# Cross-attention unit pipeline: exp weight split scheduled apart from the scores, and per-head restacking of the Q/K operands

A Trainium2 kernel in raw Bass, reviewed for correctness before it was run.

## The reference

~~~python
import numpy as np
import jax
import jax.numpy as jnp
def _softmax(x, axis=-1):
    return jax.nn.softmax(x, axis=axis)
def _gelu(x):
    return jax.nn.gelu(x, approximate=True)
def _silu(x):
    return jax.nn.silu(x)
def _sigmoid(x):
    return jax.nn.sigmoid(x)
def _layernorm(x, axis=-1, eps=1e-05):
    m = jnp.mean(x, axis=axis, keepdims=True)
    v = jnp.var(x, axis=axis, keepdims=True)
    return (x - m) / jnp.sqrt(v + eps)
def _scatter_add(tgt, idx, src, axis=0):
    return tgt.at[idx].add(src)
def _segment_sum(src, seg, n):
    return jax.ops.segment_sum(src, seg, n)
kernel_name = 'mk_xattn_ffn_d1_seqx_r4_11aa29'
def setup_inputs(seed: int=0):
    np.random.seed(seed)
    _w = jnp.asarray
    def _rec_inputs():
        import jax
        import jax.numpy as jnp
        _rk = jax.random.key(seed)
        x = 2.818e-05 + 1 * jax.random.normal(jax.random.fold_in(_rk, 1), (8, 512, 256), jnp.float32)
        _lenS = 512 - jax.random.randint(jax.random.fold_in(_rk, 7), (8,), 0, max(1, 512 // 4) + 1, jnp.int32)
        _lenS2 = 512 - jax.random.randint(jax.random.fold_in(_rk, 8), (8,), 0, max(1, 512 // 4) + 1, jnp.int32)
        _ctx_2048P = jax.random.normal(jax.random.fold_in(_rk, 11), (8, 16, 512), jnp.float32)
        _ctx_2048c = jax.random.dirichlet(jax.random.fold_in(_rk, 511), 0.3 * jnp.ones((16,), jnp.float32), (8, 512))
        _ctx_2048t = jnp.einsum('bsk,bkd->bsd', _ctx_2048c, _ctx_2048P)
        _ctx_2048t = _ctx_2048t * jax.lax.rsqrt(jnp.mean(jnp.square(_ctx_2048t)) + 1e-12) * 0.953939
        ctx_2048 = -0.000125008 + 0.999885 * (_ctx_2048t + 0.3 * jax.random.normal(jax.random.fold_in(_rk, 611), (8, 512, 512), jnp.float32))
        _validS = jnp.arange(512)[None, :] < _lenS[:, None]
        _validS2 = jnp.arange(512)[None, :] < _lenS2[:, None]
        _causal = jnp.tril(jnp.ones((512, 512), dtype=bool))
        mask_BxS2_fk1 = jnp.where(jnp.broadcast_to(_validS2[:, :], (8, 512)), 1.0, 0.0).astype(jnp.float32)
        return (x, ctx_2048, mask_BxS2_fk1)
    x, ctx_2048, mask_BxS2_fk1 = _rec_inputs()
    def _L0_xattn_setup():
        import jax, jax.numpy as jnp
        import numpy as np
        B, S, T = (32, 128, 128)
        SRC_SIZE, TGT_SIZE, OUT_SIZE, NUM_HEAD = (512, 256, 256, 8)
        HEAD_DIM = OUT_SIZE // NUM_HEAD
        key = jax.random.key(seed)
        ks = jax.random.split(key, 12)
        src = jax.random.normal(ks[0], (B, S, SRC_SIZE), dtype=jnp.float32)
        tgt = jax.random.normal(ks[1], (B, T, TGT_SIZE), dtype=jnp.float32)
        src_mask = (jax.random.uniform(ks[2], (B, S)) > 0.3).astype(jnp.float32)
        src_mask = src_mask.at[:, 0].set(1.0)
        tgt_mask = (jax.random.uniform(ks[3], (B, T)) > 0.3).astype(jnp.float32)
        tgt_mask = tgt_mask.at[:, 0].set(1.0)
        def lin(k, out_f, in_f):
            return jax.random.normal(k, (out_f, in_f), dtype=jnp.float32) / np.sqrt(in_f)
        W_src = lin(ks[4], 2 * OUT_SIZE, SRC_SIZE)
        b_src = jnp.zeros((2 * OUT_SIZE,), jnp.float32)
        W_tgt = lin(ks[5], OUT_SIZE, TGT_SIZE)
        b_tgt = jnp.zeros((OUT_SIZE,), jnp.float32)
        W_out = lin(ks[6], OUT_SIZE, OUT_SIZE + TGT_SIZE)
        b_out = jnp.zeros((OUT_SIZE,), jnp.float32)
        return {'src': src, 'tgt': tgt, 'src_mask': src_mask, 'tgt_mask': tgt_mask, 'W_src': W_src, 'b_src': b_src, 'W_tgt': W_tgt, 'b_tgt': b_tgt, 'W_out': W_out, 'b_out': b_out}
    _L0_xattn_all = _L0_xattn_setup()
    _L0_xattn_in = {k: v for k, v in _L0_xattn_all.items() if k in ('W_src', 'b_src', 'W_tgt', 'b_tgt', 'W_out', 'b_out')}
    del _L0_xattn_all
    def _L0_ffn_setup():
        import jax, jax.numpy as jnp
        import numpy as np
        B, L, D = (4, 256, 256)
        E, H, K = (16, 128, 8)
        EPS = 1e-12
        def _l2norm(v, axis=-1):
            n = jnp.sqrt(jnp.sum(v * v, axis=axis, keepdims=True))
            return v / jnp.maximum(n, EPS)
        if __name__ == '__main__':
            out = reference(**setup_inputs())
            print(out.shape)
        key = jax.random.key(seed)
        ks = jax.random.split(key, 8)
        s = lambda fan_in: 1.0 / np.sqrt(fan_in)
        return {'x': jax.random.normal(ks[0], (B, L, D), jnp.float32), 'gate_w': jax.random.normal(ks[1], (E, D), jnp.float32) * s(D), 'w_gate': jax.random.normal(ks[2], (E, D, H), jnp.float32) * s(D), 'w_up': jax.random.normal(ks[3], (E, D, H), jnp.float32) * s(D), 'w_down': jax.random.normal(ks[4], (E, H, D), jnp.float32) * s(H), 'sw_gate': jax.random.normal(ks[5], (D, H), jnp.float32) * s(D), 'sw_up': jax.random.normal(ks[6], (D, H), jnp.float32) * s(D), 'sw_down': jax.random.normal(ks[7], (H, D), jnp.float32) * s(H)}
    _L0_ffn_all = _L0_ffn_setup()
    _L0_ffn_in = {k: v for k, v in _L0_ffn_all.items() if k in ('gate_w', 'w_gate', 'w_up', 'w_down', 'sw_gate', 'sw_up', 'sw_down')}
    del _L0_ffn_all
    return {'x': x, 'ctx_2048': ctx_2048, 'mask_BxS2_fk1': mask_BxS2_fk1, 'L0_xattn_W_src': _L0_xattn_in['W_src'], 'L0_xattn_b_src': _L0_xattn_in['b_src'], 'L0_xattn_W_tgt': _L0_xattn_in['W_tgt'], 'L0_xattn_b_tgt': _L0_xattn_in['b_tgt'], 'L0_xattn_W_out': _L0_xattn_in['W_out'], 'L0_xattn_b_out': _L0_xattn_in['b_out'], 'L0_ffn_gate_w': _L0_ffn_in['gate_w'], 'L0_ffn_w_gate': _L0_ffn_in['w_gate'], 'L0_ffn_w_up': _L0_ffn_in['w_up'], 'L0_ffn_w_down': _L0_ffn_in['w_down'], 'L0_ffn_sw_gate': _L0_ffn_in['sw_gate'], 'L0_ffn_sw_up': _L0_ffn_in['sw_up'], 'L0_ffn_sw_down': _L0_ffn_in['sw_down']}
def reference(x, ctx_2048, mask_BxS2_fk1, L0_xattn_W_src, L0_xattn_b_src, L0_xattn_W_tgt, L0_xattn_b_tgt, L0_xattn_W_out, L0_xattn_b_out, L0_ffn_gate_w, L0_ffn_w_gate, L0_ffn_w_up, L0_ffn_w_down, L0_ffn_sw_gate, L0_ffn_sw_up, L0_ffn_sw_down):
    import jax
    import jax.numpy as jnp
    def _L0_xattn_ref(src, tgt, src_mask, tgt_mask, W_src, b_src, W_tgt, b_tgt, W_out, b_out):
        import jax, jax.numpy as jnp
        import numpy as np
        B, S, T = (32, 128, 128)
        SRC_SIZE, TGT_SIZE, OUT_SIZE, NUM_HEAD = (512, 256, 256, 8)
        HEAD_DIM = OUT_SIZE // NUM_HEAD
        b, s, _ = src.shape
        t = tgt.shape[1]
        src_trans = jnp.einsum('bsf,of->bso', src, W_src) + b_src
        tgt_trans = jnp.einsum('btf,of->bto', tgt, W_tgt) + b_tgt
        src_trans = src_trans * src_mask[:, :, None]
        tgt_trans = tgt_trans * tgt_mask[:, :, None]
        src_key, src_val = jnp.split(src_trans, 2, axis=2)
        k = src_key.reshape(b, s, NUM_HEAD, HEAD_DIM)
        v = src_val.reshape(b, s, NUM_HEAD, HEAD_DIM)
        q = tgt_trans.reshape(b, t, NUM_HEAD, HEAD_DIM)
        scores = jnp.einsum('bthd,bshd->bhts', q, k) / np.sqrt(HEAD_DIM)
        scores = jnp.where(src_mask[:, None, None, :] == 0, -jnp.inf, scores)
        attn = jax.nn.softmax(scores, axis=-1)
        tgt_update = jnp.einsum('bhts,bshd->bthd', attn, v).reshape(b, t, OUT_SIZE)
        cat_tgt = jnp.concatenate([tgt, tgt_update], axis=2)
        return jnp.einsum('btf,of->bto', cat_tgt, W_out) + b_out
    def _L0_ffn_ref(x, gate_w, w_gate, w_up, w_down, sw_gate, sw_up, sw_down):
        import jax, jax.numpy as jnp
        import numpy as np
        B, L, D = (4, 256, 256)
        E, H, K = (16, 128, 8)
        EPS = 1e-12
        def _l2norm(v, axis=-1):
            n = jnp.sqrt(jnp.sum(v * v, axis=axis, keepdims=True))
            return v / jnp.maximum(n, EPS)
        if __name__ == '__main__':
            out = reference(**setup_inputs())
            print(out.shape)
        b, l, d = x.shape
        xf = x.reshape(-1, d)
        logits = _l2norm(xf) @ _l2norm(gate_w).T
        scores = jax.nn.sigmoid(logits)
        topk_scores, topk_idx = jax.lax.top_k(scores, K)
        topk_w = topk_scores / jnp.sum(topk_scores, axis=-1, keepdims=True)
        combine = jnp.sum(jax.nn.one_hot(topk_idx, E, dtype=xf.dtype) * topk_w[..., None], axis=1)
        g = jnp.einsum('nd,edh->neh', xf, w_gate)
        u = jnp.einsum('nd,edh->neh', xf, w_up)
        y = jnp.einsum('neh,ehd->ned', jax.nn.silu(g) * u, w_down)
        routed = jnp.einsum('ned,ne->nd', y, combine)
        shared = jax.nn.silu(xf @ sw_gate) * (xf @ sw_up) @ sw_down
        return (routed + shared).reshape(b, l, d)
    x = x + _L0_xattn_ref(ctx_2048, _layernorm(x, axis=-1), mask_BxS2_fk1, mask_BxS2_fk1, L0_xattn_W_src, L0_xattn_b_src, L0_xattn_W_tgt, L0_xattn_b_tgt, L0_xattn_W_out, L0_xattn_b_out)
    x = x + _L0_ffn_ref(_layernorm(x, axis=-1), L0_ffn_gate_w, L0_ffn_w_gate, L0_ffn_w_up, L0_ffn_w_down, L0_ffn_sw_gate, L0_ffn_sw_up, L0_ffn_sw_down)
    return x
_drawn_inputs = setup_inputs
def setup_inputs(seed=0):
    import zlib
    import numpy as np
    out = dict(_drawn_inputs(seed))
    spreads = {'L0_xattn_b_src': (0.0, 0.1), 'L0_xattn_b_tgt': (0.0, 0.457), 'L0_xattn_b_out': (0.0, 0.1)}
    factors = {}
    for name, (base, spread) in spreads.items():
        noise = np.random.default_rng([zlib.crc32(name.encode()), seed]).standard_normal(out[name].shape)
        drawn = base * np.exp(spread * noise) if base else spread * noise
        out[name] = jnp.asarray(drawn.astype(out[name].dtype))
    for name, factor in factors.items():
        out[name] = (out[name] * factor).astype(out[name].dtype)
    return out
~~~

## The kernel before

This version failed with a data race:

~~~text
RaceCondition: Single-core race (core 0)
WRITE(e_h) without proper synchronization with prior op READ(e_h) which is PE instruction #149, but this WRITE is only synchronized with PE instructions through #148.
Prior Instruction I-1374 :  PE Matmult wait:S[e_lo]>=1 out=[dt.float32@ps3_set:[[512, 66], [1, 512]]] in=[dt.float32r@e_h_set:[[2048, 128], [1, 512]], dt.float32r@v_buf_set:[[4224, 128], [1, 66]]] start_tensor_calc=True stop_tensor_calc=False tile_size=(128, 128) tile_position=(0, 0) 
Current Instruction I-7969 : ACT Activation wait:S[exp]>=3 out=[dt.float32r@e_h_set:[[2048, 128], [1, 1024]]] in=[dt.float32@e_buf_set:[[2048, 128], [1, 1024]], 0, 1, 0] func=ActivationFunctionType.Copy  update:S[e_hi]++1
~~~

~~~python
from contextlib import ExitStack
import concourse.bass as bass
from concourse import mybir
F32 = mybir.dt.float32
F32R = mybir.dt.float32r
I32 = mybir.dt.int32
ALU = mybir.AluOpType
ACT = mybir.ActivationFunctionType
AX = mybir.AxisListType
B, S, D, F = 8, 512, 256, 512
HEADS, HD = 8, 32
E, H = 16, 128
NG = 2 * B
LN_EPS = 1e-5
L2_EPS = 1e-12
MASKED = -1e30
RSQRT_SEED = 0x5F3759DF
class Line:
    def __init__(self):
        self.todo = []
        self.seen = {}
    def wait(self, tok):
        sem, value = tok
        if self.seen.get(sem, 0) < value:
            self.seen[sem] = value
            self.todo.append((None, sem, value))
class Banks:
    def __init__(self, banks):
        self.banks = banks
        self.free = [()] * len(banks)
        self.at = 0
    def take(self):
        i = self.at
        self.at = (i + 1) % len(self.banks)
        free, self.free[i] = self.free[i], None
        assert free is not None, "a bank is taken before it is given back"
        return i, self.banks[i], list(free)
    def give(self, i, *toks):
        self.free[i] = toks
def build(nc, x, ctxT, mask, maskc, WsT, bs_k, bs_v, WtT, bt, WoT, bo, gate, wg, wu, wd, ident, out):
    cscr = nc.dram_tensor("combine_scratch", (B, E, S), F32, kind="Internal").ap()
    with ExitStack() as top:
        lines = {n: Line() for n in ("pe", "act", "dve", "pool", "sp")}
        sems, counts, pool_last = {}, {}, []
        def sem(name):
            if name not in sems:
                sems[name] = top.enter_context(nc.semaphore(name))
                counts[name] = 0
            return sems[name]
        def op(eng, name, fn, after=()):
            for t in after:
                lines[eng].wait(t)
            sem(name)
            if eng == "pool":
                for t in pool_last:
                    lines[eng].wait(t)
                pool_last[:] = [(name, counts[name] + 1)]
            counts[name] += 1
            lines[eng].todo.append((fn, name, 1))
            return name, counts[name]
        def quiet(eng, fn, after=()):
            for t in after:
                lines[eng].wait(t)
            lines[eng].todo.append((fn, None, 0))
        def dma(name, dst, src, after=(), eng="sp"):
            for t in after:
                lines[eng].wait(t)
            sem(name)
            counts[name] += 16
            dst, src = (a.bitcast(F32) if a.dtype == F32R else a for a in (dst, src))
            lines[eng].todo.append((lambda e: e.dma_start(dst, src), name, 16))
            return name, counts[name]
        def pe(name, fn, after=()):
            return op("pe", name, fn, after)
        def mms(name, out_ap, terms, after=(), start=True, stop=True):
            tok = None
            for n, (lhsT, rhs) in enumerate(terms):
                fn = (lambda l, r, s, z: lambda e: e.matmul(out_ap, l, r, start=s, stop=z))(
                    lhsT, rhs, start and n == 0, stop and n == len(terms) - 1)
                if n == len(terms) - 1:
                    tok = op("pe", name, fn, after if n == 0 else ())
                else:
                    quiet("pe", fn, after if n == 0 else ())
            return tok
        def turns(name, parts, idt, after=()):
            tok = None
            for n, (dst, src) in enumerate(parts):
                k = src.shape[0]
                fn = (lambda d, s, k: lambda e: e.transpose(d, s, idt[0:k, 0:k]))(dst, src, k)
                if n == len(parts) - 1:
                    tok = op("pe", name, fn, after if n == 0 else ())
                else:
                    quiet("pe", fn, after if n == 0 else ())
            return tok
        def act(name, dst, src, func=ACT.Copy, after=(), **kw):
            return op("act", name, lambda e: e.activation(dst, src, func, **kw), after)
        def tt(name, dst, a, b, o, after=(), eng="dve"):
            return op(eng, name, lambda e: e.tensor_tensor(dst, a, b, o), after)
        def ts(name, dst, a, s1, s2, o1, o2=None, after=(), eng="dve"):
            if o2 is None:
                return op(eng, name, lambda e: e.tensor_scalar(dst, a, s1, None, o1), after)
            return op(eng, name, lambda e: e.tensor_scalar(dst, a, s1, s2, o1, o2), after)
        def stt(name, dst, a, s, b, o1, o2, after=(), eng="dve"):
            return op(eng, name, lambda e: e.scalar_tensor_tensor(out=dst, in0=a, scalar=s, in1=b, op0=o1, op1=o2),
                      after)
        def hi3(ah, al, bh, bl):
            return [(ah, bh), (ah, bl), (al, bh)]
        def f32(ap):
            return ap.bitcast(F32)
        P = [top.enter_context(nc.psum_tensor(f"ps{i}", [128, 512], F32)) for i in range(4)]
        STP = [top.enter_context(nc.psum_tensor(f"pst{i}", [128, 2, 512], F32)) for i in range(2)]
        ring = Banks([p[:, :] for p in P[0:3]])
        o_ring = Banks([P[3][:, :]])
        def maker(stack):
            return lambda name, shape, dt=F32: stack.enter_context(nc.sbuf_tensor(name, shape, dt))
        sb = maker(top)
        ID = sb("ident_sb", [128, 128])
        X1 = sb("x1", [128, 4 * B, D])
        GTh, GTl = sb("gth", [128, 2, E], F32R), sb("gtl", [128, 2, E], F32R)
        small = {(tag, n): sb(f"rs_{n}_{tag}", shape) for n in "ab"
                 for tag, shape in (("1", [128, 4]), ("2", [128, 4]), ("n", [128, 4]), ("g", [E, 1]))}
        def rsqrt(tag, v, y, shape, after):
            sl = tuple(slice(None) for _ in shape)
            a, b = small[tag, "a"][sl], small[tag, "b"][sl]
            n = f"rsqrt_{tag}"
            t = ts(n, a.bitcast(I32), v.bitcast(I32), 1, None, ALU.arith_shift_right, after=after)
            t = ts(n, y.bitcast(I32), a.bitcast(I32), -1, RSQRT_SEED, ALU.mult, ALU.add, after=[t])
            for _ in range(4):
                t = stt(n, a, y, -0.5, y, ALU.mult, ALU.mult, after=[t])
                t = tt(n, b, a, v, ALU.mult, after=[t])
                t = stt(n, y, b, 1.5, y, ALU.add, ALU.mult, after=[t])
            return t
        def norm_stats(tag, src, st, mv, after):
            t = None
            for i in range(4):
                t = op("dve", f"bn_{tag}", (lambda i: lambda e: e.bn_stats(st[:, i, :], src[:, i, :]))(i), after)
            for i in range(4):
                t = op("dve", f"bn_{tag}", (lambda i: lambda e: e.bn_aggr(mv[:, i, :], st[:, i, :]))(i), [t])
            return t
        t_id = dma("ld_ident", ID[:, :], ident)
        p1 = ExitStack()
        s1 = maker(p1)
        CR = s1("ctx_raw", [128, 4, S])
        CH, CL = s1("ctx_h", [128, 4, S], F32R), s1("ctx_l", [128, 4, S], F32R)
        WSh, WSl = s1("wsrc_h", [128, 4, 512], F32R), s1("wsrc_l", [128, 4, 512], F32R)
        WTh, WTl = s1("wtgt_h", [128, 2, D], F32R), s1("wtgt_l", [128, 2, D], F32R)
        WOh, WOl = s1("wout_h", [128, 4, D], F32R), s1("wout_l", [128, 4, D], F32R)
        QS, KS = s1("q_stack", [128, 2, 4, S], F32R), s1("k_stack", [128, 2, 4, S], F32R)
        VB = s1("v_buf", [128, 2, 4, HEADS, 66], F32R)
        NE = 2
        EB = s1("e_buf", [128, 2, 2, S])
        EH, EL = s1("e_h", [128, NE, 2, S], F32R), s1("e_l", [128, NE, 2, S], F32R)
        FB = s1("f_buf", [128, 2, S])
        PH = {n: s1(f"{n}_h", [128, S], F32R) for n in "qk"}
        PL = {n: s1(f"{n}_l", [128, S], F32R) for n in "qk"}
        XTh, XTl = s1("xt_h", [128, 2, S], F32R), s1("xt_l", [128, 2, S], F32R)
        XN = s1("xn", [128, 4, D])
        UB = s1("u_buf", [128, 4, D])
        MB = s1("mask_rows", [128, 2, S])
        BV, BO = s1("bv_rows", [128, D]), s1("bo_rows", [128, D])
        BK, BT, MC = s1("bk", [128, 2]), s1("bt", [128, 2]), s1("mask_cols", [128, 4 * B])
        OS = s1("o_sb", [97, 2, S])
        MR = OS[96:97, :, :].bitcast(F32R)
        MX = s1("mx", [128, 2, 4, 4])
        NM = s1("nm", [4, S], F32R)
        ST1, MV1, RS1 = s1("st1", [128, 4, 6]), s1("mv1", [128, 4, 2]), s1("rs1", [128, 4])
        VE1 = s1("ve1", [128, 4])
        TU, RU = s1("tu", [128, 4, HD]), s1("ru", [128, 4, 1])
        GW, GS = s1("gate_sb", [E, D]), OS[0:E, 0, 0:D]
        GN, GR = s1("gate_n", [E, 1]), s1("gate_r", [E, 1])
        def rows(ap, n):
            return ap.rearrange("(a n) -> a n", a=1).to_broadcast([128, n])
        t_ctx = {}
        def load_ctx(b, after=()):
            t_ctx[b] = dma("ld_ctx", CR[:, :, :], ctxT[:, b * S:(b + 1) * S].rearrange("(k p) s -> p k s", p=128),
                           after)
        t_x, t_mb = {}, {}
        def load_x(b):
            t_x[b] = dma(f"ld_x{b % 2}", X1[:, 4 * b:4 * b + 4, :],
                         x[b * S:(b + 1) * S, :].rearrange("(t p) d -> p t d", p=128))
        def load_mask(b, after=()):
            t_mb[b] = dma(f"ld_mask{b % 2}", MB[:, b % 2, :],
                          mask[b:b + 1, :].to_broadcast([128, S]), after)
        load_x(0)
        wt_raw = EB[:, 0, :, :].rearrange("p a b -> p (a b)")
        t_wt = dma("ld_wt", wt_raw[:, 0:512].rearrange("p (k o) -> p k o", k=2), WtT.rearrange("(k p) o -> p k o", p=128))
        t_small = [dma("ld_small", BT[:, :], bt), dma("ld_small", BK[:, :], bs_k), dma("ld_small", MC[:, :], maskc),
                   dma("ld_small", BV[:, :], rows(bs_v, D)), dma("ld_small", BO[:, :], rows(bo, D)),
                   dma("ld_small", GW[:, :], gate)][-1]
        load_mask(0)
        load_ctx(0)
        ws_raw = f32(QS[:, 0, :, :])
        t_ws = dma("ld_ws", FB[:, :, :].rearrange("p a b -> p (a b)")[:, 0:1024].rearrange("p (k o) -> p k o", k=2),
                   WsT[0:256, :].rearrange("(k p) o -> p k o", p=128))
        ws2 = XN[:, :, :].rearrange("p t d -> p (t d)")
        t_ws2 = dma("ld_ws2", UB[:, :, :].rearrange("p t d -> p (t d)").rearrange("p (k o) -> p k o", k=2),
                    WsT[256:512, :].rearrange("(k p) o -> p k o", p=128))
        wo_raw = EB[:, 1, :, :].rearrange("p a b -> p (a b)")
        t_wo = dma("ld_wo", wo_raw.rearrange("p (k o) -> p k o", k=4), WoT.rearrange("(k p) o -> p k o", p=128))
        load_x(1)
        load_mask(1)
        def split(name, raw, h, l, after, lo_eng="dve"):
            t = act(f"{name}_hi", h, raw, after=after)
            return tt(f"{name}_lo", l, raw, f32(h), ALU.subtract, after=[t], eng=lo_eng)
        t_k = [op("pool", "ones", lambda e: e.memset(f32(QS[96:98, :, :, :]), 1.0)),
               op("pool", "ones", lambda e: e.memset(f32(KS[96:98, :, :, :]), 1.0)),
               op("pool", "ones", lambda e: e.memset(f32(VB[:, :, :, :, 64:66]), 1.0))][-1]
        xn_tok, xt_tok, xt_read, sub = {}, {}, {}, {}
        def prep_x(b, after=()):
            xs = X1[:, 4 * b:4 * b + 4, :]
            t = norm_stats("1", xs, ST1, MV1, [t_x[b], *after])
            t = ts("ve1", VE1[:, :], MV1[:, :, 1], LN_EPS, None, ALU.add, after=[t])
            t = rsqrt("1", VE1[:, :], RS1[:, :], [128, 4], [t])
            for i in range(4):
                t = ts("xn", XN[:, i, :], xs[:, i, :], MV1[:, i, 0:1], RS1[:, i:i + 1], ALU.subtract, ALU.mult,
                       after=[t, *xt_read.get(b - 1, ())])
            xn_tok[b] = t
            bo4 = BO[:, :].rearrange("p (a d) -> p a d", a=1).to_broadcast([128, 4, D])
            sub[b] = tt("x_bo", xs, xs, bo4, ALU.add, after=[t, t_small], eng="pool")
        def turn_x(b):
            toks = []
            for j in range(2):
                i, bank, free = ring.take()
                t = turns("xt", [(bank[:, 128 * q:128 * q + 128], XN[:, q, 128 * j:128 * j + 128]) for q in range(4)],
                          ID, [xn_tok[b], t_id, *free])
                if j == 1:
                    xt_read[b] = [t]
                t1 = act("xt_hi", XTh[:, j, :], bank, after=[t, *y0_tok.get(b - 1, ()), *uo_tok.get(b - 2, ())])
                t2 = tt("xt_lo", XTl[:, j, :], bank, f32(XTh[:, j, :]), ALU.subtract, after=[t1])
                ring.give(i, t2)
                toks.append(t2)
            xt_tok[b] = toks
        ctx_tok, ctx_read = {}, {}
        def split_ctx(b):
            t = None
            for k in range(0, 4, 2):
                t1 = act("ctx_hi", CH[:, k:k + 2, :], CR[:, k:k + 2, :], after=[t_ctx[b], *ctx_read.get(b - 1, ())])
                t = tt("ctx_lo", CL[:, k:k + 2, :], CR[:, k:k + 2, :], f32(CH[:, k:k + 2, :]), ALU.subtract, after=[t1])
            ctx_tok[b] = t
            if b + 1 < B:
                load_ctx(b + 1, [t])
        f_read = {0: (), 1: ()}
        stk_tok, stk_last = {}, {}
        st_done, m_done = {}, {}
        def project(g, which):
            b, j = divmod(g, 2)
            o = slice(128 * j, 128 * j + 128)
            i, bank, free = ring.take()
            if which == "q":
                terms = [z for k in range(2) for z in hi3(WTh[:, k, o], WTl[:, k, o], XTh[:, k, :], XTl[:, k, :])]
                t = mms("q_proj", bank, terms, [*xt_tok[b], t_wtl, *free])
                bias, fb = BT[:, j:j + 1], 0
                if j == 1:
                    q_read[b] = [t]
            else:
                terms = [z for k in range(4) for z in hi3(WSh[:, k, o], WSl[:, k, o], CH[:, k, :], CL[:, k, :])]
                t = mms("k_proj", bank, terms, [ctx_tok[b], t_wsl, *free])
                bias, fb = BK[:, j:j + 1], 1
                if j == 1:
                    ctx_read[b] = [t]
            t = stt(f"{which}_f", FB[:, fb, :], bank, bias, MB[:, b % 2, :], ALU.add, ALU.mult,
                    after=[t, t_mb[b], t_small, *f_read[fb]])
            ring.give(i, t)
            t1 = act(f"{which}_hi", PH[which][:, :], FB[:, fb, :], after=[t, *stk_last.get(g - 1, ())])
            t2 = tt(f"{which}_lo", PL[which][:, :], FB[:, fb, :], f32(PH[which][:, :]), ALU.subtract, after=[t1])
            f_read[fb] = (t2,)
            return t2
        mr_tok = {}
        def mask_bias(b):
            mr_tok[b] = ts("mask_bias", MR[:, b % 2, :], MB[96:97, b % 2, :], 0.0, MASKED, ALU.is_equal, ALU.mult,
                           after=[t_mb[b], *stk_last.get(2 * b - 3, ())])
        def stack(g, tq, tk):
            b, z = g // 2, g % 2
            last = []
            for h in range(4):
                r = slice(32 * h, 32 * h + 32)
                n = f"stack{z}{h}"
                w = [tq, tk, t_k, mr_tok[b], *st_done.get((g - 2, h), ())]
                dma(n, QS[0:32, z, h, :], PH["q"][r, :], w)
                dma(n, QS[32:64, z, h, :], PL["q"][r, :])
                dma(n, QS[64:96, z, h, :], PH["q"][r, :])
                dma(n, KS[0:32, z, h, :], PH["k"][r, :])
                dma(n, KS[32:64, z, h, :], PH["k"][r, :])
                dma(n, KS[64:96, z, h, :], PL["k"][r, :])
                stk_tok[g, h] = dma(n, KS[96:97, z, h, :], MR[:, b % 2, :])
                last.append(stk_tok[g, h])
            stk_last[g] = last
        v_tok, av_last = {}, {}
        vt_read = [()]
        def values(b, half):
            i, bank, free = ring.take()
            for n in range(2):
                tok = slice(128 * (2 * half + n), 128 * (2 * half + n) + 128)
                terms = [(l, r) for k in range(4) for r, l in
                         hi3(WSh[:, k, 256:512], WSl[:, k, 256:512], CH[:, k, tok], CL[:, k, tok])]
                t = mms("v_proj", bank[:, 256 * n:256 * n + 256], terms, [ctx_tok[b], t_wsl, *free])
            if half == 1:
                ctx_read[b] = [*ctx_read.get(b, ()), t]
            vt = FB[:, 0, :].rearrange("p (n d) -> p n d", n=2)
            bv = BV[:, :].rearrange("p (a d) -> p a d", a=1).to_broadcast([128, 2, D])
            t = tt("v_f", vt, bank.rearrange("p (n d) -> p n d", n=2), bv, ALU.add, after=[t, t_small, *f_read[0]])
            ring.give(i, t)
            for n in range(2):
                k = 2 * half + n
                v = VB[:, b % 2, k, :, :]
                m = MC[:, 4 * b + k:4 * b + k + 1]
                src = vt[:, n, :].rearrange("p (h d) -> p h d", h=HEADS)
                t1 = act("v_hi", v[:, :, 0:32], src, after=[t, t_k, *av_last.get(b - 2, ())], scale=m)
                t2 = stt("v_lo", v[:, :, 32:64], src, m, f32(v[:, :, 0:32]), ALU.mult, ALU.subtract, after=[t1])
            f_read[0] = (t2,)
            v_tok[b] = t2
        y0_tok, uo_tok, q_read = {}, {}, {}
        def add_out(name, b, half, kk, hi, lo, after):
            i, bank, free = ring.take()
            for n in range(2):
                tok = slice(128 * (2 * half + n), 128 * (2 * half + n) + 128)
                terms = [z for k in range(2) for z in
                         hi3(hi[:, k, tok], lo[:, k, tok], WOh[:, kk + k, :], WOl[:, kk + k, :])]
                t = mms(name, bank[:, 256 * n:256 * n + 256], terms, [*after, t_wol, *free])
            xs = X1[:, 4 * b + 2 * half:4 * b + 2 * half + 2, :]
            sub[b] = tt(f"{name}_add", xs, bank.rearrange("p (n d) -> p n d", n=2), xs, ALU.add, after=[t, sub[b]])
            ring.give(i, sub[b])
            return t
        def y0(b, half):
            t = add_out("y0", b, half, 0, XTh, XTl, xt_tok[b])
            if half == 1:
                y0_tok[b] = [t]
        nm_tok, mx_read = {}, {}
        mx_tok = {}
        def maxes(g, h):
            z = g % 2
            t = None
            for q in range(4):
                i, bank, free = ring.take()
                t = mms("s_max", bank, [(QS[0:97, z, h, 128 * q:128 * q + 128], KS[0:97, z, h, :])],
                        [stk_tok[g, h], *free])
                t2 = op("dve", "max", (lambda bank, q: lambda e: e.tensor_reduce(
                    MX[:, z, q, h:h + 1], bank, AX.X, ALU.max))(bank, q), [t, *mx_read.get(g - 2, ())])
                ring.give(i, t2)
            mx_tok[g] = t2
        def shift(g):
            z = g % 2
            i, bank, free = ring.take()
            t = turns("mx_t", [(bank[0:4, 128 * q:128 * q + 128], MX[:, z, q, :]) for q in range(4)], ID,
                      [mx_tok[g], t_id, *free])
            mx_read[g] = [t]
            t = act("nm", NM[:, :], bank[0:4, :], after=[t, *nm_tok.get(g - 1, ())], scale=-1.0)
            ring.give(i, t)
            for h in range(4):
                tk = dma(f"ld_nm{z}", QS[97:98, z, h, :], NM[h:h + 1, :], [t])
            nm_tok[g] = [tk]
        units = [(g, h, u) for g in range(NG) for h in range(4) for u in range(2)]
        ex_tok, lo_tok, hi_tok, av_tok, st_tok = {}, {}, {}, {}, {}
        def scores(n):
            g, h, u = units[n]
            z = g % 2
            ps = STP[n % 2]
            for i in range(2):
                k = 2 * u + i
                t = mms("s_t", ps[:, i, :], [(KS[0:98, z, h, 128 * k:128 * k + 128], QS[0:98, z, h, :])],
                        [stk_tok[g, h], *nm_tok[g], *ex_tok.get(n - 2, ())])
            if u == 1:
                st_done[g, h] = [t]
            e = EB[:, n % 2, :, :]
            t = act("exp", e, ps[:, :, :], ACT.Exp, after=[t, *lo_tok.get(n - 2, (t_wol,))], scale=HD ** -0.5)
            ex_tok[n] = [t]
            t = act("e_hi", EH[:, n % NE, :, :], e, after=[t, *av_tok.get(n - NE, ())])
            lo_tok[n] = [tt("e_lo", EL[:, n % NE, :, :], e, f32(EH[:, n % NE, :, :]), ALU.subtract, after=[t],
                            eng="pool")]
        o_bank = [None]
        os_read = {}
        u_tok, u_read = {}, {}
        def attend(n):
            g, h, u = units[n]
            b = g // 2
            hh = 4 * (g % 2) + h
            if u == 0:
                o_bank[0] = o_ring.take()
            i, bank, free = o_bank[0]
            terms = []
            for k in range(2):
                v = VB[:, b % 2, 2 * u + k, hh, :]
                terms += [(v, EH[:, n % NE, k, :]), (v, EL[:, n % NE, k, :])]
            t = mms("av", bank[0:66, :], terms, [v_tok[b], *lo_tok[n], *free], start=u == 0, stop=u == 1)
            av_tok[n] = [t]
            if u == 0:
                return
            if h == 3 and g % 2 == 1:
                av_last[b] = [t]
            w = (n // 2) % 2
            t = act("o_sb", OS[0:66, w, :], bank[0:66, :], after=[t, *os_read.get(n // 2 - 2, ())])
            o_ring.give(i, t)
            late.append(lambda: finish(n, t))
        late = []
        def finish(n, t):
            g, h, _ = units[n]
            b = g // 2
            hh = 4 * (g % 2) + h
            w = (n // 2) % 2
            i, bank, free = ring.take()
            o = bank[:, 0:264].rearrange("p (q c) -> p q c", q=4)
            t = turns("o_t", [(o[:, q, :], OS[0:66, w, 128 * q:128 * q + 128]) for q in range(4)], ID, [t, t_id, *free])
            os_read[n // 2] = [t]
            tr = op("dve", "o_norm", lambda e: e.reciprocal(RU[:, :, :], o[:, :, 64:65]), [t, *u_tok.get("last", ())])
            r = RU[:, :, :].to_broadcast([128, 4, HD])
            dst = UB[:, :, HD * hh:HD * hh + HD]
            t1 = tt("o_norm", TU[:, :, :], o[:, :, 0:32], r, ALU.mult, [tr])
            t2 = tt("o_norm", dst, o[:, :, 32:64], r, ALU.mult, [tr, t_wsl, *u_read.get(b - 1, ())])
            ring.give(i, t2)
            t3 = tt("o_norm", dst, dst, TU[:, :, :], ALU.add, [t1, t2])
            u_tok["last"] = [t3]
            u_tok[b] = t3
        ut_tok = {}
        def turn_u(b, j):
            i, bank, free = ring.take()
            t = turns("u_t", [(bank[:, 128 * q:128 * q + 128], UB[:, q, 128 * j:128 * j + 128]) for q in range(4)], ID,
                      [u_tok[b], *free])
            if j == 1:
                u_read[b] = [t]
            t1 = act("ut_hi", UTh[:, j, :], bank, after=[t, *uo_tok.get(b - 1, ())])
            t2 = tt("ut_lo", UTl[:, j, :], bank, f32(UTh[:, j, :]), ALU.subtract, after=[t1])
            ring.give(i, t2)
            ut_tok[b] = [*ut_tok.get(b, ()), t2]
        UTh, UTl = s1("ut_h", [128, 2, S], F32R), s1("ut_l", [128, 2, S], F32R)
        def out2(b, half):
            t = add_out("y1", b, half, 2, UTh, UTl, ut_tok[b])
            if half == 1:
                uo_tok[b] = [t]
        t_wtl = split("wt", wt_raw[:, 0:512].rearrange("p (k o) -> p k o", k=2), WTh[:, :, :], WTl[:, :, :], [t_wt])
        prep_x(0)
        split_ctx(0)
        split("ws", FB[:, :, :], WSh[:, 0:2, :], WSl[:, 0:2, :], [t_ws])
        t_wsl = split("ws", UB[:, :, :].rearrange("p t d -> p (t d)").rearrange("p (k o) -> p k o", k=2),
                      WSh[:, 2:4, :], WSl[:, 2:4, :], [t_ws2])
        f_read = {0: (t_wsl,), 1: (t_wsl,)}
        t_wol = split("wo", wo_raw.rearrange("p (k o) -> p k o", k=4), WOh[:, :, :], WOl[:, :, :], [t_wo])
        t = act("gate_sq", GS, GW[:, :], ACT.Square, after=[t_small], accum_out=GN[:, :])
        t = ts("gate_n", GN[:, :], GN[:, :], 1e-30, None, ALU.max, after=[t])
        t = rsqrt("g", GN[:, :], GR[:, :], [E, 1], [t])
        t = ts("gate_n", GR[:, :], GR[:, :], 1.0 / L2_EPS, None, ALU.min, after=[t])
        t = ts("gate_n", GW[:, :], GW[:, :], GR[:, 0:1], None, ALU.mult, after=[t])
        i, bank, free = ring.take()
        gb = bank[:, 0:2 * E].rearrange("p (k e) -> p k e", k=2)
        t = turns("gate_t", [(gb[:, k, :], GW[:, 128 * k:128 * k + 128]) for k in range(2)], ID, [t, t_id, *free])
        t = act("gate_hi", GTh[:, :, :], gb, after=[t])
        t_gate = tt("gate_lo", GTl[:, :, :], gb, f32(GTh[:, :, :]), ALU.subtract, after=[t])
        ring.give(i, t_gate)
        tq = {}
        def pieces(g):
            if g >= NG:
                return []
            b, j = divmod(g, 2)
            def q():
                tq[g] = project(g, "q")
            def k():
                tk = project(g, "k")
                stack(g, tq[g], tk)
            if j == 0:
                def first():
                    if b > 0:
                        split_ctx(b)
                    mask_bias(b)
                    turn_x(b)
                return [first, q, k, lambda: y0(b, 0), lambda: y0(b, 1)]
            def nxt():
                if b + 2 < B:
                    load_x(b + 2)
                    load_mask(b + 2, stk_last[g])
                if b + 1 < B:
                    prep_x(b + 1)
            return [q, k, lambda: values(b, 0), lambda: values(b, 1), nxt]
        for g in range(2):
            for p in pieces(g):
                p()
            if g == 0:
                for h in range(4):
                    maxes(0, h)
                shift(0)
        scores(0)
        scores(1)
        for g in range(NG):
            b = g // 2
            fill = [[] for _ in range(8)]
            if g + 1 < NG:
                for h in range(4):
                    fill[h].append(lambda h=h: maxes(g + 1, h))
                fill[3].append(lambda: shift(g + 1))
            pp = pieces(g + 2)
            for n, p in enumerate(pp):
                fill[[1, 3, 4, 5, 6][n]].append(p)
            if g % 2 == 0 and b > 0:
                fill[2].append(lambda: turn_u(b - 1, 0))
                fill[2].append(lambda: turn_u(b - 1, 1))
                fill[6].append(lambda: out2(b - 1, 0))
                fill[7].append(lambda: out2(b - 1, 1))
            for s in range(8):
                n = 8 * g + s
                for p in fill[s]:
                    p()
                if n + 2 < len(units):
                    scores(n + 2)
                attend(n)
                while len(late) > (1 if s % 2 else 0):
                    late.pop(0)()
        while late:
            late.pop(0)()
        for j in range(2):
            turn_u(B - 1, j)
        for half in range(2):
            out2(B - 1, half)
        p1.close()
        names = {n: {m for f, m, _ in lines[n].todo if f is not None and m} for n in lines}
        ends = [(m, counts[m]) for n in lines for m in sorted(names[n])]
        for n in lines:
            for tkn in ends:
                lines[n].wait(tkn)
        p2 = ExitStack()
        s2 = maker(p2)
        GUh, GUl = s2("gu_h", [128, E + 1, 2, 2, H], F32R), s2("gu_l", [128, E + 1, 2, 2, H], F32R)
        DNh, DNl = s2("dn_h", [128, E + 1, D], F32R), s2("dn_l", [128, E + 1, D], F32R)
        WR = s2("w_raw", [128, 3, 6, 128])
        X2h, X2l = s2("x2_h", [128, 2, 2, S], F32R), s2("x2_l", [128, 2, 2, S], F32R)
        XM = s2("xm", [128, 4, D])
        ST2, MV2, RS2 = s2("st2", [128, 4, 6]), s2("mv2", [128, 4, 2]), s2("rs2", [128, 4])
        VE2, V2, RN = s2("ve2", [128, 4]), s2("v2", [128, 4]), s2("rn", [128, 4])
        LG, SC, REP = s2("lg", [128, 4, E]), s2("sc", [128, 4, E]), s2("rep", [128, 4, E])
        T8, TS8 = s2("t8", [128, 4, 8]), s2("ts8", [128, 4, 1])
        CT = s2("ct", [E, S])
        NC = 4
        CB = s2("cb", [128, NC, S])
        SG, QB = s2("sg", [128, 2, S]), s2("qb", [128, 2, S])
        HHB, HLB = s2("hh", [128, 2, S], F32R), s2("hl", [128, 2, S], F32R)
        YT = s2("yt", [128, 2, S])
        OB = s2("ob", [128, 2, D])
        YP = STP[0]
        GP = Banks([P[0][:, :], P[1][:, :], STP[1][:, 0, :], STP[1][:, 1, :]])
        mis = Banks([P[2][:, :], P[3][:, :]])
        NR = 3
        w_tok, wr_free = {}, {}
        def load_w(e):
            z = e % NR
            n = f"ld_w{z}"
            w = list(wr_free.get(e - NR, ()))
            dma(n, WR[:, z, 0:2, :], wg[e].rearrange("(k p) h -> p k h", p=128), w)
            dma(n, WR[:, z, 2:4, :], wu[e].rearrange("(k p) h -> p k h", p=128))
            return dma(n, WR[:, z, 4:6, :].rearrange("p a b -> p (a b)"), wd[e])
        w_ld = {}
        def split_w(e):
            z = e % NR
            raw = WR[:, z, 0:4, :]
            gh = GUh[:, e].rearrange("p a k h -> p (a k) h")
            gl = GUl[:, e].rearrange("p a k h -> p (a k) h")
            t1 = act("gu_hi", gh, raw, after=[w_ld[e]])
            t2 = tt("gu_lo", gl, raw, f32(gh), ALU.subtract, after=[t1])
            raw = WR[:, z, 4:6, :].rearrange("p a b -> p (a b)")
            t1 = act("dn_hi", DNh[:, e, :], raw, after=[w_ld[e]])
            t3 = tt("dn_lo", DNl[:, e, :], raw, f32(DNh[:, e, :]), ALU.subtract, after=[t1])
            w_tok[e] = [t2, t3]
            wr_free[e] = [t2, t3]
        x2_tok, x2_read, c_tok, xm_read, ct_read = {}, {}, {}, {}, {}
        lg_prev = [()]
        def pre_norm(b):
            xs = X1[:, 4 * b:4 * b + 4, :]
            t = norm_stats("2", xs, ST2, MV2, [])
            t = ts("ve2", VE2[:, :], MV2[:, :, 1], LN_EPS, None, ALU.add, after=[t])
            t = rsqrt("2", VE2[:, :], RS2[:, :], [128, 4], [t])
            for i in range(4):
                t2 = ts("xm", XM[:, i, :], xs[:, i, :], MV2[:, i, 0:1], RS2[:, i:i + 1], ALU.subtract, ALU.mult,
                        after=[t, *xm_read.get(b - 1, ())])
            t = tt("v2", V2[:, :], RS2[:, :], RS2[:, :], ALU.mult, [t])
            t = stt("v2", V2[:, :], V2[:, :], float(D), MV2[:, :, 1], ALU.mult, ALU.mult, [t])
            t = ts("v2", V2[:, :], V2[:, :], 1e-30, None, ALU.max, after=[t])
            t = rsqrt("n", V2[:, :], RN[:, :], [128, 4], [t])
            t = ts("v2", RN[:, :], RN[:, :], 1.0 / L2_EPS, None, ALU.min, after=[t])
            x2_tok[b] = (t2, t)
        def pre_turn(b, j):
            i, bank, free = mis.take()
            t = turns("x2t", [(bank[:, 128 * q:128 * q + 128], XM[:, q, 128 * j:128 * j + 128]) for q in range(4)], ID,
                      [x2_tok[b][0], *free])
            xm_read[b] = [t]
            t1 = act("x2_hi", X2h[:, b % 2, j, :], bank, after=[t, *x2_read.get(b - 2, ())])
            t2 = tt("x2_lo", X2l[:, b % 2, j, :], bank, f32(X2h[:, b % 2, j, :]), ALU.subtract, after=[t1])
            mis.give(i, t2)
            x2_tok[b] = (*x2_tok[b], t2)
        def pre_gate(b):
            z = b % 2
            i, bank, free = mis.take()
            lp = bank[:, 0:4 * E].rearrange("p (q e) -> p q e", q=4)
            for q in range(4):
                tok = slice(128 * q, 128 * q + 128)
                terms = [y for k in range(2) for y in
                         hi3(X2h[:, z, k, tok], X2l[:, z, k, tok], GTh[:, k, :], GTl[:, k, :])]
                t = mms("logit", lp[:, q, :], terms, [*x2_tok[b], t_gate, *free])
            rn = RN[:, :].rearrange("p (q a) -> p q a", a=1).to_broadcast([128, 4, E])
            t = tt("lg", LG[:, :, :], lp, rn, ALU.mult, [t, *lg_prev[0]])
            mis.give(i, t)
            t = act("tanh", SC[:, :, :], LG[:, :, :], ACT.Tanh, after=[t], scale=0.5)
            t = ts("lg", SC[:, :, :], SC[:, :, :], 0.5, 0.5, ALU.mult, ALU.add, after=[t])
            for q in range(4):
                t2 = op("dve", "lg", (lambda q: lambda e: e.max(T8[:, q, :], SC[:, q, :]))(q), [t])
            for q in range(4):
                t3 = op("dve", "lg", (lambda q: lambda e: e.match_replace(
                    REP[:, q, :], T8[:, q, :], SC[:, q, :], 0.0))(q), [t2])
            t4 = op("dve", "lg", lambda e: e.tensor_reduce(TS8[:, :, :], T8[:, :, :], AX.X, ALU.add), [t3])
            t4 = op("dve", "lg", lambda e: e.reciprocal(TS8[:, :, :], TS8[:, :, :]), [t4])
            t3 = tt("lg", SC[:, :, :], SC[:, :, :], REP[:, :, :], ALU.subtract, [t4])
            t3 = tt("lg", LG[:, :, :], SC[:, :, :], TS8[:, :, :].to_broadcast([128, 4, E]), ALU.mult, [t3])
            i, bank, free = mis.take()
            t = turns("c_t", [(bank[0:E, 128 * q:128 * q + 128], LG[:, q, :]) for q in range(4)], ID, [t3, *free])
            lg_prev[0] = (t,)
            t = act("ct", CT[:, :], bank[0:E, :], after=[t, *ct_read.get(b - 1, ())])
            mis.give(i, t)
            c_tok[b] = dma("st_ct", cscr[b], CT[:, :], [t])
            ct_read[b] = [c_tok[b]]
        todo = [(b, e) for b in range(B) for e in range(E + 1)]
        routed = [(b, e) for b, e in todo if e < E]
        cb_tok, cb_read, cb_next = {}, {}, [0]
        def load_c(upto):
            while cb_next[0] < min(upto, len(routed)):
                m = cb_next[0]
                b, e = routed[m]
                if b not in c_tok:
                    return
                w = [c_tok[b], *cb_read.get(m - NC, ())]
                cb_tok[m] = dma(f"ld_cb{m % NC}", CB[:, m % NC, :], cscr[b, e:e + 1, :].to_broadcast([128, S]), w)
                cb_next[0] += 1
        h_tok, d_tok, sg_read, qb_read = {}, {}, {}, {}
        def gate_up(n):
            b, e = todo[n]
            z = b % 2
            ps, toks = [], []
            for a in range(2):
                i, bank, free = GP.take()
                terms = [y for k in range(2) for y in
                         hi3(GUh[:, e, a, k, :], GUl[:, e, a, k, :], X2h[:, z, k, :], X2l[:, z, k, :])]
                toks.append(mms("gu", bank, terms, [*w_tok[e], *x2_tok[b], *free]))
                ps.append((i, bank))
            if e == E:
                x2_read[b] = [toks[1]]
            w = n % 2
            t = act("silu", SG[:, w, :], ps[0][1], ACT.Silu, after=[toks[0], *sg_read.get(n - 2, ())])
            GP.give(ps[0][0], t)
            t = tt("hq", QB[:, w, :], ps[1][1], SG[:, w, :], ALU.mult, [toks[1], t, *qb_read.get(n - 2, ())])
            GP.give(ps[1][0], t)
            sg_read[n] = [t]
            if e < E:
                m = b * E + e
                t = tt("hc", QB[:, w, :], QB[:, w, :], CB[:, m % NC, :], ALU.mult, [t, cb_tok[m]])
                cb_read[m] = [t]
            t1 = act("h_hi", HHB[:, w, :], QB[:, w, :], after=[t, *d_tok.get(n - 2, ())])
            h_tok[n] = tt("h_lo", HLB[:, w, :], QB[:, w, :], f32(HHB[:, w, :]), ALU.subtract, [t1])
            qb_read[n] = [h_tok[n]]
        y_free, yt_read, ob_read = [()], [()], {}
        def down(n):
            b, e = todo[n]
            w = n % 2
            for j in range(2):
                o = slice(128 * j, 128 * j + 128)
                terms = hi3(DNh[:, e, o], DNl[:, e, o], HHB[:, w, :], HLB[:, w, :])
                t = mms("dn", YP[:, j, :], terms, [h_tok[n], *w_tok[e], *(y_free[0] if e == 0 else ())],
                        start=e == 0, stop=e == E)
            d_tok[n] = [t]
            if e == E:
                t = act("yt", YT[:, :, :], YP[:, :, :], after=[t, *yt_read[0]])
                y_free[0] = (t,)
                tail.append((b, t))
        tail = []
        def store(b, t, half):
            i, bank, free = mis.take()
            o = bank.rearrange("p (n d) -> p n d", n=2)
            parts = [(o[:, n, 128 * j:128 * j + 128], YT[:, j, 128 * (2 * half + n):128 * (2 * half + n) + 128])
                     for n in range(2) for j in range(2)]
            t = turns("y_t", parts, ID, [t, *free])
            yt_read[0] = (t,)
            q = 4 * b + 2 * half
            t = tt("o_add", OB[:, :, :], o, X1[:, q:q + 2, :], ALU.add, [t, *ob_read.get(q - 2, ())])
            mis.give(i, t)
            r = b * S + 256 * half
            ob_read[q] = [dma("st_out", out[r:r + 256, :].rearrange("(n p) d -> p n d", p=128), OB[:, :, :], [t])]
        for e in range(NR):
            w_ld[e] = load_w(e)
        pre_norm(0)
        split_w(0)
        pre_turn(0, 0)
        pre_turn(0, 1)
        pre_gate(0)
        load_c(NC)
        N = len(todo)
        for n in range(N + 1):
            if n < N:
                b, e = todo[n]
                if b == 0:
                    if e + 1 <= E:
                        split_w(e + 1)
                    if e + NR <= E:
                        w_ld[e + NR] = load_w(e + NR)
                load_c(b * E + min(e, E) + NC)
                gate_up(n)
                if b + 1 < B:
                    if e == 6:
                        pre_norm(b + 1)
                    if e == 8:
                        pre_turn(b + 1, 0)
                        pre_turn(b + 1, 1)
                    if e == 10:
                        pre_gate(b + 1)
                if tail and e in (2, 3):
                    store(*tail[0], e - 2)
                    if e == 3:
                        tail.pop(0)
            if n >= 1:
                down(n - 1)
        for half in range(2):
            store(*tail[0], half)
        p2.close()
        lines["sp"].wait(("st_out", counts["st_out"]))
        lines["sp"].wait(("st_ct", counts["st_ct"]))
        with nc.Block() as block:
            def play(line):
                def run(e):
                    for fn, name, value in line.todo:
                        if fn is None:
                            e.wait_ge(sems[name], value)
                        else:
                            ins = fn(e)
                            if name is not None:
                                ins.then_inc(sems[name], value)
                return run
            block.sync(play(lines["sp"]))
            block.tensor(play(lines["pe"]))
            block.scalar(play(lines["act"]))
            block.vector(play(lines["dve"]))
            block.gpsimd(play(lines["pool"]))
def kernel(x, ctx_2048, mask_BxS2_fk1, L0_xattn_W_src, L0_xattn_b_src, L0_xattn_W_tgt, L0_xattn_b_tgt,
           L0_xattn_W_out, L0_xattn_b_out, L0_ffn_gate_w, L0_ffn_w_gate, L0_ffn_w_up, L0_ffn_w_down,
           L0_ffn_sw_gate, L0_ffn_sw_up, L0_ffn_sw_down):
    import numpy as np
    import concourse.bacc as bacc
    from concourse.bass_utils import run_bass_kernel_spmd
    a = np.asarray
    c = np.ascontiguousarray
    ins = {
        "x": c(a(x).reshape(B * S, D)),
        "ctxT": c(a(ctx_2048).reshape(B * S, F).T),
        "mask": c(a(mask_BxS2_fk1)),
        "maskc": c(a(mask_BxS2_fk1).reshape(4 * B, 128).T),
        "WsT": c(a(L0_xattn_W_src).T),
        "bs_k": c(a(L0_xattn_b_src)[0:D].reshape(2, 128).T),
        "bs_v": c(a(L0_xattn_b_src)[D:2 * D]),
        "WtT": c(a(L0_xattn_W_tgt).T),
        "bt": c(a(L0_xattn_b_tgt).reshape(2, 128).T),
        "WoT": c(a(L0_xattn_W_out).T),
        "bo": c(a(L0_xattn_b_out)),
        "gate": c(a(L0_ffn_gate_w)),
        "wg": c(np.concatenate([a(L0_ffn_w_gate), a(L0_ffn_sw_gate)[None]])),
        "wu": c(np.concatenate([a(L0_ffn_w_up), a(L0_ffn_sw_up)[None]])),
        "wd": c(np.concatenate([a(L0_ffn_w_down), a(L0_ffn_sw_down)[None]])),
        "ident": np.eye(128, dtype=np.float32),
    }
    nc = bacc.Bacc("TRN2", target_bir_lowering=False, num_devices=1)
    aps = {n: nc.dram_tensor(f"in_{n}", v.shape, mybir.dt.from_np(v.dtype), kind="ExternalInput").ap()
           for n, v in ins.items()}
    out = nc.dram_tensor("out_x", (B * S, D), F32, kind="ExternalOutput").ap()
    build(nc, **aps, out=out)
    r = run_bass_kernel_spmd(nc, [{f"in_{n}": v for n, v in ins.items()}], core_ids=[0])
    return r.results[0]["out_x"].reshape(B, S, D)
~~~

## The change

The exp result of a unit is now turned into its high and low matmul operands in a separate step, `weights(n)`. That step is emitted after `attend(n-2)`, so the write of `EH`/`EL` can wait on the attention matmuls that last read the slot. Restacking of Q and K for group g+2 is also divided: heads 0 to 2 at step 4 and head 3 at step 6, each once the score matmuls of the same head in group g have been emitted. An assert states that condition, and the fill pieces now carry their own step numbers.

~~~diff
--- before.py
+++ after.py
@@ -268,13 +268,13 @@
         mr_tok = {}
         def mask_bias(b):
             mr_tok[b] = ts("mask_bias", MR[:, b % 2, :], MB[96:97, b % 2, :], 0.0, MASKED, ALU.is_equal, ALU.mult,
                            after=[t_mb[b], *stk_last.get(2 * b - 3, ())])
-        def stack(g, tq, tk):
+        def stack(g, heads, tq, tk):
             b, z = g // 2, g % 2
-            last = []
-            for h in range(4):
+            for h in heads:
                 r = slice(32 * h, 32 * h + 32)
+                assert g < 2 or (g - 2, h) in st_done
                 n = f"stack{z}{h}"
                 w = [tq, tk, t_k, mr_tok[b], *st_done.get((g - 2, h), ())]
                 dma(n, QS[0:32, z, h, :], PH["q"][r, :], w)
                 dma(n, QS[32:64, z, h, :], PL["q"][r, :])
@@ -282,10 +282,10 @@
                 dma(n, KS[0:32, z, h, :], PH["k"][r, :])
                 dma(n, KS[32:64, z, h, :], PH["k"][r, :])
                 dma(n, KS[64:96, z, h, :], PL["k"][r, :])
                 stk_tok[g, h] = dma(n, KS[96:97, z, h, :], MR[:, b % 2, :])
-                last.append(stk_tok[g, h])
-            stk_last[g] = last
+            if h == 3:
+                stk_last[g] = [stk_tok[g, i] for i in range(4)]
         v_tok, av_last = {}, {}
         vt_read = [()]
         def values(b, half):
             i, bank, free = ring.take()
@@ -346,10 +346,10 @@
             mx_read[g] = [t]
             t = act("nm", NM[:, :], bank[0:4, :], after=[t, *nm_tok.get(g - 1, ())], scale=-1.0)
             ring.give(i, t)
             for h in range(4):
-                tk = dma(f"ld_nm{z}", QS[97:98, z, h, :], NM[h:h + 1, :], [t])
-            nm_tok[g] = [tk]
+                ld = dma(f"ld_nm{z}", QS[97:98, z, h, :], NM[h:h + 1, :], [t])
+            nm_tok[g] = [ld]
         units = [(g, h, u) for g in range(NG) for h in range(4) for u in range(2)]
         ex_tok, lo_tok, hi_tok, av_tok, st_tok = {}, {}, {}, {}, {}
         def scores(n):
             g, h, u = units[n]
@@ -363,8 +363,11 @@
                 st_done[g, h] = [t]
             e = EB[:, n % 2, :, :]
             t = act("exp", e, ps[:, :, :], ACT.Exp, after=[t, *lo_tok.get(n - 2, (t_wol,))], scale=HD ** -0.5)
             ex_tok[n] = [t]
+        def weights(n):
+            e = EB[:, n % 2, :, :]
+            t = ex_tok[n][0]
             t = act("e_hi", EH[:, n % NE, :, :], e, after=[t, *av_tok.get(n - NE, ())])
             lo_tok[n] = [tt("e_lo", EL[:, n % NE, :, :], e, f32(EH[:, n % NE, :, :]), ALU.subtract, after=[t],
                             eng="pool")]
         o_bank = [None]
@@ -444,51 +447,53 @@
         t = turns("gate_t", [(gb[:, k, :], GW[:, 128 * k:128 * k + 128]) for k in range(2)], ID, [t, t_id, *free])
         t = act("gate_hi", GTh[:, :, :], gb, after=[t])
         t_gate = tt("gate_lo", GTl[:, :, :], gb, f32(GTh[:, :, :]), ALU.subtract, after=[t])
         ring.give(i, t_gate)
-        tq = {}
+        tq, tk = {}, {}
         def pieces(g):
             if g >= NG:
                 return []
             b, j = divmod(g, 2)
             def q():
                 tq[g] = project(g, "q")
             def k():
-                tk = project(g, "k")
-                stack(g, tq[g], tk)
+                tk[g] = project(g, "k")
+                stack(g, range(3), tq[g], tk[g])
+            def last():
+                stack(g, [3], tq[g], tk[g])
             if j == 0:
                 def first():
                     if b > 0:
                         split_ctx(b)
                     mask_bias(b)
                     turn_x(b)
-                return [first, q, k, lambda: y0(b, 0), lambda: y0(b, 1)]
+                return [(1, first), (3, q), (4, k), (5, lambda: y0(b, 0)), (6, last), (6, lambda: y0(b, 1))]
             def nxt():
                 if b + 2 < B:
                     load_x(b + 2)
                     load_mask(b + 2, stk_last[g])
                 if b + 1 < B:
                     prep_x(b + 1)
-            return [q, k, lambda: values(b, 0), lambda: values(b, 1), nxt]
+            return [(1, q), (4, k), (5, lambda: values(b, 0)), (6, lambda: values(b, 1)), (6, last), (6, nxt)]
         for g in range(2):
-            for p in pieces(g):
+            for _, p in pieces(g):
                 p()
             if g == 0:
                 for h in range(4):
                     maxes(0, h)
                 shift(0)
-        scores(0)
-        scores(1)
+        for n in range(2):
+            scores(n)
+            weights(n)
         for g in range(NG):
             b = g // 2
             fill = [[] for _ in range(8)]
             if g + 1 < NG:
                 for h in range(4):
                     fill[h].append(lambda h=h: maxes(g + 1, h))
                 fill[3].append(lambda: shift(g + 1))
-            pp = pieces(g + 2)
-            for n, p in enumerate(pp):
-                fill[[1, 3, 4, 5, 6][n]].append(p)
+            for at, p in pieces(g + 2):
+                fill[at].append(p)
             if g % 2 == 0 and b > 0:
                 fill[2].append(lambda: turn_u(b - 1, 0))
                 fill[2].append(lambda: turn_u(b - 1, 1))
                 fill[6].append(lambda: out2(b - 1, 0))
@@ -499,8 +504,10 @@
                     p()
                 if n + 2 < len(units):
                     scores(n + 2)
                 attend(n)
+                if n + 2 < len(units):
+                    weights(n + 2)
                 while len(late) > (1 if s % 2 else 0):
                     late.pop(0)()
         while late:
             late.pop(0)()
~~~

## The check

The check is the build for the chip, then a run in the instruction-level simulator with its race detector on. The run must end, and the outputs must be finite and agree with the reference within bounds. The ways it can end:

A. it passes
B. a data race: two accesses to the same memory (SBUF, PSUM or DRAM) that nothing orders, a PSUM bank conflict among them
C. a semaphore race: a wait that different increments can meet, or an increment or clear that is not ordered with a wait and can change what the wait sees
D. deadlock or hang: instructions wait on each other for ever, whether the build finds the cycle, the simulator stops, or the run times out
E. NaN or inf turns up in an output or on the way
F. wrong values: finite, but they differ from the reference by more than the check allows
G. a read of memory that was never written or still holds another tile's data, or an access out of bounds
H. the build refuses the kernel: no space, an operand or instruction that the hardware rules do not allow, or a check of the builder such as low-precision accumulation
I. the chip stops the program with an error

## The review, before the run

**How ordering works here.** Tokens are (semaphore, count) pairs created at emission. Every wait names an increment emitted earlier and each engine runs in emission order, so a cyclic wait cannot form. The real hazard is a `.get(key, ())` that runs before its token exists and silently drops the wait. The reported race was that: `av_tok.get(n - NE)` was evaluated before `attend`. Each such lookup needs checking.

**EH/EL.** Trip n emits `scores(n+2)`, `attend(n)`, `weights(n+2)`. `weights(n+2)` looks up `av_tok[n]`, set one call earlier. `e_lo` on Pool waits for `e_hi`, so `EL` is covered transitively. `attend(n)` needs `lo_tok[n]`, emitted in trip n-2, or in the prologue for units 0 and 1.

**EB and STP.** `exp(n+2)` waits on `lo_tok[n]`, which exists. `e_lo(n)` follows `e_hi(n)`, so both readers of `EB` are done. The score matmuls wait on `ex_tok[n]`.

**QS/KS restack.** Before step 4 of group g, scores are emitted up to local unit 5, so heads 0, 1 and 2 have `st_done`. Before step 6 they reach unit 7, so head 3 has it. Both asserts hold. The `maxes` reads of the same slots precede these matmuls on PE. `maxes(g+2, 3)` runs at step 3 of the next trip, after `last` at step 6.

**QS row 97.** The `ld_nm` DMA waits on `nm`, which waits on `mx_t`. PE issues `mx_t` after every score matmul of group g-1.

**stk_last.** It is set only when `h == 3`, in `last`. `last` precedes `nxt` in fill 6, so `load_mask(b + 2, stk_last[g])` finds it. `project(g+2)` runs one trip after `last` for g+1, so `PH`/`PL` are protected. `mask_bias(b)` waits on group 2b-3. Group 2b-4 is implied, because `q_hi` of 2b-3 waited for it and `q_lo` on DVE followed.

**ctx, XT, V.** `ctx_read[b]` is set by `k` at step 4 and extended by `values(b, 1)` at step 6, both before `split_ctx(b+1)`. The XT rewrite waits on `xt` transposes, which follow all older PE reads. `av_last[b-2]` is complete two trips before `values(b)`.

**UB and the late queue.** An odd step keeps one `finish`, and an even step flushes. The last head of b-1 is flushed at step 0, and `turn_u` runs in fill 2. The first `finish` of b comes after that fill, so `u_read[b-1]` exists. `os_read` for two pairs back is also set in time.

**PSUM.** Three ring banks are each given back in the function that took them. `o_ring` is taken at u=0 and returned at u=1. The four `P` tensors plus two double `STP` tensors make eight banks. Groups sharing a bank run one after another, so a later start leaves finished data alone, as the Trainium skill's PSUM page describes.

**Semaphores.** Each `stack` use adds 7 × 16 = 112, and waiters use the full total. The next use is issued only after PE has waited for the previous total. No name is shared by two engines, and roughly 115 semaphores are in use.

**Second phase.** It is unchanged but was not reached by the earlier run. All engines wait for every phase-one count before SBUF is reused. `load_c` reaches at most m = 16b+e+3, so `cb_read[m-4]` exists. `d_tok[n-2]`, `x2_read[b-2]`, `wr_free[e-3]`, `yt_read` and `ob_read` are all emitted before use. `cscr` reads wait on `st_ct`.

**Names.** `tk` is now an outer dict, and `shift` uses a local `ld`. Loop lambdas read `g` and `b` within their own trip.

**Shapes and numerics.** Operands are unchanged. Hi/lo splitting keeps at least three product terms, the softmax shift is common to a row, and masked keys reach exp at about -1e30 and give 0. Top-8 selection could flip on a near tie in a few tokens.

**Least trust.** The steady state from unit 2 onward and the whole second phase deserve the least trust, since the previous run stopped before them.

Chances: A 0.86, B 0.05, C 0.01, D 0.01, E 0.01, F 0.04, G 0.005, H 0.01, I 0.005.

Forecast: A

## The result

The version passed the check.

## Why

**The write that raced.** In the earlier version `scores(n + 2)` looked up `av_tok.get(n - NE, ())` for its own unit before `attend(n)` had run. The key was missing, the default `()` came back, and no wait was emitted. The tool text fits this. The ACT write waits for `S[exp]>=3`, and `exp` counts one per unit, so it is the third unit, unit 2. The PE read it collides with waits for `S[e_lo]>=1`, so it belongs to `attend(0)`. With `NE = 2`, units 0 and 2 share a slot of `EH`.

Now the loop emits `scores(n + 2)`, `attend(n)`, `weights(n + 2)`. The lookup finds `av_tok[n]`, whose count comes from the last of the four matmuls that read the slot. `EL` is covered because `e_lo` waits for `e_hi`. Calling `weights(n + 2)` ahead of `attend(n)` would restore the old emission order and the reported race.

**Splitting `exp` from `e_hi`.** `EB` now lives longer on ACT, but `exp` still waits on `lo_tok.get(n - 2, (t_wol,))`. That token was made by `weights` of the unit two back, two trips earlier or, for units 0 and 1, in the prologue. ACT runs `exp(n+2)`, then `o_sb` of unit n if it is due, then `e_hi(n+2)`. Each waits only on increments emitted earlier, so no circle forms.

**The restack of Q and K.** The earlier version held the same kind of gap here. For an even group, `k` stood at step 4. Scores had then been emitted up to local unit 5, so `st_done` for head 3 did not exist. For an odd group, `k` stood at step 3, with scores up to local unit 4, so heads 2 and 3 were missing. Their DMAs could have overwritten `QS` and `KS` before the score matmuls of group g read them. No run above reports this one; it follows from counting.

After the change, heads 0 to 2 are stacked at step 4, with units up to 5 emitted, and head 3 at step 6, with units up to 7. The line `assert g < 2 or (g - 2, h) in st_done` turns a missing token into a build failure. Leaving `k` at step 3 for odd groups would trip it at head 2 (not run).

**Sources of the delayed head.** Head 3 now reads `PH`, `PL` and `MR` two steps later than heads 0 to 2 do. `project` of the next group waits on `stk_last.get(g - 1, ())`, and `stk_last` is filled only `if h == 3`, when all four tokens exist. `last` stands before `nxt` in step 6, so `load_mask(b + 2, stk_last[g])` finds its key. With the two swapped, that lookup would raise `KeyError` while the kernel is built (not run).

**The other PE-ordered reuses.** `QS[97:98]` is rewritten after `nm`, which waits on `mx_t`. PE issues `mx_t` after every score matmul of the group that used the slot before. `XTh` is likewise protected by the `xt` transposes, although `q_read` is never used as a wait.

**What the evidence does not settle.** Two repairs went in together, and no run shows either alone. The pass covers the second phase, which the change does not touch, but no run isolates its waits or the float32r splitting.

## On a chip

The Trainium skill's page "ScalarE: Activation LUTs" says that exp is a table fit with a budget of 400 ULP and that functions come in table sets. Nothing shown isolates how the chip's Exp, Tanh and Silu tables move the result, including a top-8 choice near a tie. Nothing shown reports a run on a chip.

## The review in hindsight

The forecast was right. The deciding step was to treat `.get(key, ())` before its token exists as the real hazard, and then to check the emission order of each lookup: "`weights(n+2)` looks up `av_tok[n]`, set one call earlier." The step counts for the restack, unit 5 before step 4 and unit 7 before step 6, closed the second place.

One real gap is that the review did not set the old step numbers beside the new ones. Under "QS/KS restack" it found that both asserts hold, but not that the earlier version lacked `st_done` for head 3 in even groups and for heads 2 and 3 in odd groups. That comparison explains why some heads had to be stacked at a later step than before.

## What to carry to other kernels

Where waits are looked up while the code is being emitted, a default such as `.get(key, ())` drops an ordering without any message if the producer is emitted later. For each reused slot, write out the emission order of one trip and check that the tokens covering all of its readers exist when the next writer looks them up. When one such gap is reported, count the other lookups of the same form, and put an assert where a missing token is allowed only for the first trips.
